# A change to a kernel

A Trainium2 kernel in raw Bass. Each change is traced through the code before it is run; then its result is given, and at the end why.

## The inputs

From the reference program:

~~~python
kernel_name = 'mk_gps_d1_gnn_r8_9b73bc'
~~~

The reference program's inputs, by name, type and shape:

~~~text
x: float32 [1250, 512]
src: int32 [21250]
dst: int32 [21250]
L0_gnn_gate_W: float32 [512, 4]
L0_gnn_gate_b: float32 [4]
L0_gnn_Wl: float32 [4, 2, 512, 512]
L0_gnn_bl: float32 [4, 2, 512]
L0_gnn_Wr: float32 [4, 2, 512, 512]
L0_mix_w_qkv: float32 [512, 1536]
L0_mix_w_out: float32 [512, 512]
L0_mix_b_out: float32 [512]
L0_ffn_gate_w: float32 [16, 512]
L0_ffn_expert_bias: float32 [16]
L0_ffn_shared_gate_up: float32 [1024, 512]
L0_ffn_shared_down: float32 [512, 512]
L0_ffn_expert_gate_up: float32 [16, 1024, 512]
L0_ffn_expert_down: float32 [16, 512, 512]
~~~

## The kernel

This version passes the check below. Parts that the changes do not touch are left out, as marked.

~~~python
import math
from contextlib import ExitStack
import concourse.bass as bass
from concourse import mybir
from concourse.alu_op_type import AluOpType as ALU
F32, F32R, BF16 = mybir.dt.float32, mybir.dt.float32r, mybir.dt.bfloat16
I16, I32, U32 = mybir.dt.int16, mybir.dt.int32, mybir.dt.uint32
ACT = mybir.ActivationFunctionType
AX = mybir.AxisListType
P = 128
N, D, E = 1250, 512, 21250
NT = math.ceil(N / P)
NP = NT * P
LAST = N - (NT - 1) * P
KD = D // P
# ... lines 16 to 18 left out
ET = math.ceil(E / P)
EFULL = E // P
ETAIL = E - EFULL * P
WIN = 32
NW = NP // WIN
VISITS = 6
LONG = 3 * NW
ETP = ET + VISITS
KEY = NP + WIN
WC = NT * WIN
# ... lines 29 to 32 left out
O_AFTER = {5: 0, 6: 1, 7: 2, 9: 3, 10: 4, 11: 5}
DEN = 72
# ... lines 35 to 42 stand in the diff
HP = 4
VW = 130
NE, TOPK, FF = 16, 3, 512
GU = 2 * FF
ROUTED = (TOPK * N + NE * P) // P
TILES = NT + ROUTED
ROW = 528
# ... lines 50 to 56 stand in the diff
LIVE_OF, LIVE_N = NE + 1, 2 * NE + 1
def program(nc, x, src, dst, gate_w, gate_b, wl, bl, wr, w_qkv, w_out, b_out, ffn_gate, ffn_bias,
# ... lines 59 to 61 left out
    def at(name, shape, dtype, offset):
# ... lines 63 to 65 left out
    def here(name, shape, dtype):
        n = size[dtype]
        for s in shape[1:]:
            n *= s
        t = at(name, shape, dtype, place[0])
        place[0] += (n + 31) // 32 * 32
        assert base + place[0] <= nc.sbuf_usable_end, (name, place[0])
        return t
    ident = here("ident", [P, P], F32)
    valid = here("valid", [P, NT], F32)
    coef = here("coef", [P, NT, GE], F32)
    inv_nat = here("inv_nat", [P, NT], F32)
    stats = here("stats", [P, NT, 6], F32)
# ... lines 79 to 85 stand in the diff
    pref4 = here("pref4", [P, NT, GE], F32)
    fill = here("fill", [P, ROW], F32)
    place[0] = X0 = (place[0] + 255) // 256 * 256
# ... lines 89 to 95 stand in the diff
    V0 = place[0]
    V = here("V", [P, NT, HP, VW], F32)
    QT = here("QT", [P, KD, NP], F32)
    W0 = place[0]
    WQKV = here("WQKV", [P, KD, 3 * D], F32)
    WO = [at(f"WO{s}", [P, KD, D], t, W0 + m * KD * D * 4)
# ... lines 102 to 131 left out
    ok = here("ok", [NW, 3, ET], F32)
    it_t = here("it_t", [NW, 2, ET], F32)
    lohi = here("lohi", [NW, 5], F32)
    row_f = here("row_f", [1, 3 * NW], F32)
    row_d = here("row_d", [1, NW], F32)
    place[0] = X0
# ... lines 138 to 143 stand in the diff
    AT0 = X0 + NT * D * 4 * 2 + KD * NP * 4
    place[0] = AT0
    hs = [[here(f"hs{s}{i}", [P, KD, P], F32R) for s in ("XH", "XL", "AH", "AL")] for i in range(2)]
    agt = [here(f"agt{s}", [P, KD, P], F32R) for s in "HL"]
# ... lines 148 to 150 left out
    XN_H = at("XN_H", [P, NT, D], F32R, R0)
# ... lines 152 to 171 left out
    aconv_low = here("aconv_low", [P, NT, P], F32R)
    aconv = [here(f"aconv{i}", [P, NT, P], F32R) for i in range(2)]
    upper4 = here("upper4", [P, P], F32)
    ones4 = here("ones4", [P, P], F32)
    cnt4 = here("cnt4", [P, 6, GE], F32)
# ... lines 177 to 183 stand in the diff
    ht = [here(f"ht{s}", [P, KD, P], F32R) for s in "HL"]
    GUW = [here(f"GUW{s}", [P, 2, KD, GU], F32R) for s in "HL"]
    DNW = [here(f"DNW{s}", [P, 2, KD, D], F32R) for s in "HL"]
    raw = here("raw", [P, WB, D], F32)
# ... lines 188 to 199 left out
    XR = here("XR", [P, NT, ROW], F32)
# ... lines 201 to 223 left out
    which = here("which", [P, 2, NE, NE], F32)
    upper = here("upper", [P, P], F32)
    ones2 = here("ones2", [P, P], F32)
    B = [ctx.enter_context(nc.psum_tensor(f"B{i}", [P, 512], F32)) for i in range(8)]
    counts = nc.dram_tensor("counts", [ROWS, AROW], F32, kind="Internal").ap()
    hidden = nc.dram_tensor("hidden", [ROWS, D], F32, kind="Internal").ap()
    chosen_ids = nc.dram_tensor("chosen_ids", [(GTILES + 2) * P, 16], U32, kind="Internal").ap()
    slots = nc.dram_tensor("slots", [(TILES + 1) * P, ROW], F32, kind="Internal").ap()
    def sem(name):
        return ctx.enter_context(nc.semaphore(name))
    ready = {n: sem(n) for n in (
# ... lines 235 to 238 left out
        "at_pe", "den_pe", "den_done", "at_factor", "at_whole", "at_h", "at_done", "wo_h", "wo_l", "o_pe", "o_done", "mix_setup",
# ... lines 240 to 248 stand in the diff
        "prep_pe", "prep_h", "prep_l", "xg_in", "xt_tpe", "xt_h", "xt_l", "gate_pe", "up_pe",
        "sig_done", "hid_done", "h_tpe", "ht_h", "ht_l", "dn_pe", "y_done", "y_added", "y_free", "meta_done",
        "t_chain", "xg_read", "waited",
# ... lines 252 to 257 stand in the diff
    def cols(n):
        return slice(n * P, (n + 1) * P)
    def wait_first(eng, name, value):
        eng.wait_ge(S[name], value)
        eng.sem_inc(S["waited"], 1)
# ... lines 263 to 269 left out
    def tile_counter(eng, name):
        count = eng.alloc_register(name)
        eng.reg_mov(count, 0)
        return count
    def tiles_before(eng, count, e):
        return eng.snap(count, min_val=e, max_val=GTILES - GE + e)
    def chosen_tiles(eng, count, e, n, tile, between=lambda: None):
        tile(tiles_before(eng, count, e), True)
        eng.reg_add(count, count, 1)
        between()
        with eng.If(n > 1):
# ... lines 281 to 288 stand in the diff
    def bank4(b):
        return B[b][:, :].rearrange("p (k n) -> p k n", k=KD)
    def live_experts(eng):
        return eng.value_load(nt_i[0:1, LIVE_N:LIVE_N + 1], min_val=TOPK, max_val=NE)
# ... lines 293 to 310 left out
    def _(sp):
# ... lines 312 to 315 left out
        sp.dma_start(X[0:LAST, NT - 1, :], x[(NT - 1) * P:N, :]).then_inc(x_in[-1], 16)
# ... lines 317 to 322 left out
                         t[EFULL * P:E].rearrange("(t p) -> t p", t=1)).then_inc(S["edge_in"], 16)
# ... lines 324 to 330 stand in the diff
            n = min(per, TILES + 1 - t)
# ... lines 332 to 336 left out
        def first_weights(e):
            for k, t in ((0, wr), (KD, wl)):
                sp.dma_start(W1R[:, k:k + KD, :], t[e, 0].rearrange("(k p) n -> p k n", p=P)).then_inc(S["w1_in"], 16)
        def second_weights(e):
            for k, t in ((0, wr), (KD, wl)):
# ... lines 342 to 348 stand in the diff
        sp.dma_start(out[(NT - 1) * P:N, :], X[0:LAST, NT - 1, :]).then_inc(S["x_out"], 16)
        sp.wait_ge(S["gm_made"], 1)
        row_bias(b1, 0, 0, "b1_in")
        row_bias(b2, 0, 1, "b2_in")
        sp.dma_start(chosen_ids.rearrange("(t p) c -> p t c", p=P), padid[:, :].unsqueeze(1).to_broadcast([P, GTILES + 2, 16]))\
# ... lines 354 to 360 stand in the diff
            for i in range(NT):
                sp.wait_ge(S["t_done"], e * NT + i + 1)
                if i == 0 and e > 0:
                    s, _ = tiles_of(sp, e)
                    wait_first(sp, "ow_in", s * 16)
                sp.dma_start(hidden[i * P:(i + 1) * P, :], tr[i % 2][:, :]).then_inc(t_out[i % 2], 16)
# ... lines 367 to 381 left out
        wait_first(sp, "ar_in", tiles_of(sp, GE - 1)[0] * 16 + 48)
        for r in range(WB // RB):
            w = sh_gu[r * RB * P:(r + 1) * RB * P, :] if r < 2 else sh_dn
            sp.dma_start(raw[:, r * RB:(r + 1) * RB, :], w.rearrange("(q p) d -> p q d", p=P)).then_inc(raw_in[r], 16)
        made = tiles_made(sp)
# ... lines 387 to 393 stand in the diff
        wait_first(sp, "y2_added", early * 16 + 16)
        for t0 in range(0, NT - 1, X_TILES):
            if t0 == X_TILES:
                wait_first(sp, "y2_added", made * 16 + 16)
            sp.dma_start(X[:, t0:t0 + X_TILES, :],
                         out[t0 * P:(t0 + X_TILES) * P, :].rearrange("(t p) d -> p t d", p=P)).then_inc(x_in[t0 // X_TILES], 16)
        sp.wait_ge(S["x_zero"], 2)
        sp.dma_start(X[0:LAST, NT - 1, :], out[(NT - 1) * P:N, :]).then_inc(x_in[-1], 16)
# ... lines 402 to 408 left out
        def next_rows():
# ... lines 410 to 412 left out
            sp.dma_start(xg[:, :], slots[bass.ds(g * P + P, P), :]).then_inc(S["xg_in"], 16)
# ... lines 414 to 422 left out
        for r in range(WB // RB):
            sp.wait_ge(S["prep_pe"], WB + (r + 1) * RB)
            raw_blocks(chosen, r)
        live_n = live_experts(sp)
        with sp.Fori(1, live_n - 1) as e:
# ... lines 428 to 430 left out
            for r in range(WB // RB):
                sp.wait_ge(S["prep_pe"], e * WB + (WB + (r + 1) * RB))
# ... lines 433 to 441 left out
    def _(pool):
        done = [0]
        def link(ins):
            done[0] += 1
            ins.then_inc(S["pool_chain"], 1)
            pool.wait_ge(S["pool_chain"], done[0])
# ... lines 448 to 454 left out
        link(pool.affine_select(out=ident[:, :], in_=ident[:, :], compare_op=ALU.not_equal, fill=1.0,
                                base=0, pattern=[[-1, P]], channel_multiplier=1))
        link(pool.memset(valid[:, :], 1.0))
        link(pool.affine_select(out=valid[:, :], in_=valid[:, :], compare_op=ALU.is_ge, fill=0.0,
                                base=N - 1, pattern=[[-P, NT]], channel_multiplier=-1))
# ... lines 460 to 488 left out
        link(pool.affine_select(out=heads[:, :, :, :], in_=heads[:, :, :, :], compare_op=ALU.is_ge, fill=0.0,
                                base=0, pattern=[[32 * P // 2, 3], [P, HP], [1, P]], channel_multiplier=-P // 2))
        link(pool.affine_select(out=heads[:, :, :, :], in_=heads[:, :, :, :], compare_op=ALU.is_ge, fill=0.0,
                                base=P // 2 - 1, pattern=[[-32 * P // 2, 3], [-P, HP], [-1, P]],
                                channel_multiplier=P // 2))
        pool.sem_inc(S["mix_setup"], 1)
        pool.wait_ge(S["o_pe"], NT)
        pool.wait_ge(S["at_ready"], 1)
# ... lines 497 to 500 left out
        link(pool.memset(upper4[:, :], 1.0))
# ... lines 502 to 508 stand in the diff
            for k in range(GSEL):
                pool.indirect_dma_start(
                    out=chosen_ids, out_offset=bass.IndirectOffsetOnAxis(ap=sl4_u[0:r, k, i:i + 1], axis=0),
# ... lines 512 to 516 left out
        def take(which, g):
            pool.tensor_copy(idx[which][:, :], gs[:, bass.ds(g, 1), 0]).then_inc(S["g_idx"], 1)
        def row_counts():
            pool.indirect_dma_start(
                out=arow[:, :], out_offset=None, in_=counts,
                in_offset=bass.IndirectOffsetOnAxis(ap=idx[0][:, 0:1], axis=0)).then_inc(S["ar_in"], 16)
        pool.wait_ge(S["gs_in"], 16)
        pool.wait_ge(S["x_out"], 32)
# ... lines 525 to 537 left out
        def own_rows(g, taken, stored=None):
            wait_first(pool, "owt_pe", g + 1)
            take(1, g)
            if stored is not None:
                for t in t_out:
                    pool.wait_ge(t, stored)
            wait_first(pool, "g_idx", taken)
            pool.indirect_dma_start(
# ... lines 546 to 557 stand in the diff
        row_counts()
        count = tile_counter(pool, "pool_chosen")
        for e in range(GE):
            _, n = tiles_of(pool, e)
            g = tiles_before(pool, count, e)
# ... lines 563 to 591 left out
        link(pool.affine_select(out=upper[:, :], in_=upper[:, :], compare_op=ALU.is_gt, fill=0.0,
                                base=0, pattern=[[1, P]], channel_multiplier=-1))
# ... lines 594 to 637 left out
        add_rows(pool.snap(tile_no, min_val=NT + TOPK, max_val=TILES))
    @block.scalar
    def _(act):
# ... lines 641 to 643 left out
        for i in range(NT):
            act.wait_ge(S["xt_pe"], i + 1)
            act.activation(XT[:, :, cols(i)], B[i % 2][:, :].rearrange("p (k n) -> p k n", k=KD),
                           ACT.Copy).then_inc(S["xt_done"], 1)
# ... lines 648 to 654 stand in the diff
            act.wait_ge(S["ft_relu"], n + 1)
# ... lines 656 to 666 left out
        for i in range(NT):
# ... lines 668 to 676 left out
            act.activation(V[:, i, :, 0:P], B[4 + i % 2][:, :].rearrange("p (h m) -> p h m", h=HP),
                           ACT.Copy).then_inc(S["v_done"], 1)
            window_pair(PAIR_AFTER_V[i])
        def at_high(n):
            (c, w), h = CHUNKS[n // HP], n % HP
            act.wait_ge(S["at_whole"], n + 1)
            act.activation(QH[:, h, c:c + w], expo[n % 3][:, 0:w], ACT.Copy).then_inc(S["at_h"], 1)
        act.wait_ge(S["wqkv_in"], 32)
        act.activation(WO[1][:, :, :], WO[0][:, :, :], ACT.Copy).then_inc(S["wo_h"], 1)
        window_pair(PAIR_AFTER_DEN)
        act.wait_ge(S["kv_pe"], HP)
        for n in range(NT):
            act.activation(XN_H[:, n, :], XN[:, n, :], ACT.Copy).then_inc(S["xn_h"], 1)
        for n in range(12):
# ... lines 691 to 694 left out
            act.activation(expo[n % 3][:, 0:w], B[2 + n % 2][:, 0:w], ACT.Copy).then_inc(S["at_factor"], 1)
# ... lines 696 to 698 left out
        def w1_high(e, k):
            act.wait_ge(S["w1_in"], e * 32 + 32)
            act.activation(W1[0][:, k, :], W1R[:, k, :], ACT.Copy).then_inc(S["w1_h"], 1)
        def w2_high(e, k):
            act.wait_ge(S["w2_in"], e * 32 + 32)
            act.activation(W2[0][:, k, :], W2R[:, k, :], ACT.Copy).then_inc(S["w2_h"], 1)
        def rows_high(u):
            if u >= 2:
                act.wait_ge(S["l1_pe"], u - 1)
            i = u % NT
# ... lines 709 to 732 stand in the diff
                act.wait_ge(S["ar_made"], NT)
# ... lines 734 to 737 left out
            if i >= 2:
# ... lines 739 to 779 stand in the diff
            act.activation(dest, bank4(PREP_BANKS[q % PRING]), ACT.Copy).then_inc(S["prep_h"], 1)
# ... lines 781 to 786 left out
        def logits_out(i):
            act.wait_ge(S["f_lg"], i + 1)
            act.activation(lgT[:, cols(i)], B[5][0:NE, 0:P], ACT.Copy).then_inc(S["f_lgdone"], 1)
        for i in range(NT):
# ... lines 791 to 795 left out
            act.activation(xft[i % 2][:, :, :], bank4(i % 2), ACT.Copy).then_inc(S["xt_done"], 1)
# ... lines 797 to 800 left out
        act.activation(xt[0][:, :, :], bank4(2), ACT.Copy).then_inc(S["xt_h"], 1)
# ... lines 802 to 804 left out
        def xt_high(n):
            act.wait_ge(S["xt_tpe"], n)
            act.activation(xt[0][:, :, :], bank4(2), ACT.Copy).then_inc(S["xt_h"], 1)
# ... lines 808 to 810 left out
        def rows(g):
# ... lines 812 to 814 left out
            act.activation(y[:, :], B[5][:, :], ACT.Copy, scale=y_gate[:, 0:1]).then_inc(S["y_done"], 1)
        def tile(e, first, shared_next=None):
            g = act.snap(tile_no, min_val=0, max_val=TILES - 1)
            par = (e + 1) & 1 if first else None
            def blocks(*qs):
                for q in qs if first else ():
                    wait_first(act, "prep_pe", e * WB + (WB + q + 1))
# ... lines 822 to 825 left out
                    act.activation(dest.rearrange("p o k n -> p (o k) n"), bank4(PREP_BANKS[q % PRING]),
                                   ACT.Copy).then_inc(S["prep_h"], 1)
# ... lines 828 to 834 left out
            act.activation(ht[0][:, :, :], bank4(2), ACT.Copy).then_inc(S["ht_h"], 1)
            act.reg_add(tile_no, tile_no, 1)
        experts(act, tile)
        rows(act.snap(tile_no, min_val=NT + TOPK, max_val=TILES))
    @block.vector
    def _(dve):
        done = [0]
        def link(ins):
            done[0] += 1
            ins.then_inc(S["chain"], 1)
            dve.wait_ge(S["chain"], done[0])
        def normalise_groups():
# ... lines 847 to 858 left out
            def rows(c):
# ... lines 860 to 935 left out
        def one_hots(slot, v, tile_col, window):
            dve.tensor_scalar(low1[:, slot, v, :], iota_low[:, :], lowT[:, tile_col], None, ALU.is_equal)
            return dve.tensor_scalar(key1[:, slot, v, :], iota_key[:, :], keyT[:, tile_col],
                                     neg_win[:, window], ALU.subtract, ALU.is_equal)
        def hot_pair(p):
            for w in (2 * p, 2 * p + 1):
# ... lines 942 to 944 left out
                for v in range(VISITS):
                    one_hots(w % 2, v, bass.ds(lo + v, 1), slice(w, w + 1)).then_inc(S["hot_ready"], 1)
# ... lines 947 to 1012 left out
        long = dve.value_load(bounds_i[0:1, LONG:LONG + 1], min_val=0, max_val=ETP)
        def windows_done():
            dve.wait_ge(S["win_done"], NW)
# ... lines 1016 to 1034 stand in the diff
            link(dve.memset(pref4[:, 0, :], 0.0))
            for i in range(1, NT):
# ... lines 1037 to 1039 left out
        def residual(i):
# ... lines 1041 to 1045 left out
            dve.tensor_tensor(X[:, i, :], X[:, i, :], B[4 + i % 2][:, :], ALU.add).then_inc(S["o_done"], 1)
# ... lines 1047 to 1065 left out
                gating[i]()
        def low_counts(i):
# ... lines 1068 to 1074 stand in the diff
        def w1_low(e, k):
            dve.wait_ge(S["w1_h"], e * K2 + k + 1)
            rest(W1[1][:, k, :], W1R[:, k, :], W1[0][:, k, :]).then_inc(S["w1_l"], 1)
        def w2_low(e, k):
            dve.wait_ge(S["w2_h"], e * K2 + k + 1)
            rest(W2[1][:, k, :], W2R[:, k, :], W2[0][:, k, :]).then_inc(S["w2_l"], 1)
        def rows_low(u):
# ... lines 1082 to 1084 left out
            rest(hs[i % 2][3][:, :, :], AXT[:, :, cols(i)], hs[i % 2][2][:, :, :]).then_inc(S["hs_l"], 1)
        def rows_out(i):
            dve.wait_ge(S["ag_tpe"], i + 1)
            dve.tensor_copy(AXT[:, :, cols(i)], bank4(i % 2)).then_inc(S["ag_done"], 1)
        def chosen_slots():
# ... lines 1090 to 1106 left out
            for k in range(GSEL):
                link(dve.tensor_tensor(tmp4[:, :, :], rank4[:, :, :], pick4[:, k, :, :], ALU.mult))
                link(dve.tensor_reduce(sl4[:, k, :], tmp4[:, :, :], AX.X, ALU.add))
# ... lines 1110 to 1128 stand in the diff
            dve.tensor_copy(rows[:, INV:INV + 1], inv_nat[:, i:i + 1])
            link(dve.tensor_copy(rows[:, COEF:COEF + GE], coef[:, i, :]))
            dve.sem_inc(S["ar_made"], 1)
# ... lines 1132 to 1141 left out
        dve.sem_inc(S["ep_read"], 1)
# ... lines 1143 to 1162 stand in the diff
            dve.wait_ge(S["b2_in"], 16 * (e + 1))
# ... lines 1164 to 1166 left out
        count = tile_counter(dve, "dve_chosen")
        for e in range(GE):
# ... lines 1169 to 1174 stand in the diff
                if u >= 2:
                    dve.wait_ge(t_out[i % 2], 16 * ((NT + u) // 2))
# ... lines 1177 to 1180 left out
                dve.wait_ge(S["gh_done"], u + 1)
# ... lines 1182 to 1195 stand in the diff
                dve.wait_ge(S["g_chain"], g * 2 + 2)
# ... lines 1197 to 1206 stand in the diff
            def next_weights():
# ... lines 1208 to 1214 stand in the diff
        for q in range(WB):
            dve.wait_ge(S["prep_h"], q + 1)
            pair = [w[:, 0, :, cols(q)] for w in GUW] if q < GU // P else [w[:, 0, :, cols(q - GU // P)] for w in DNW]
            low_part(pair[1], pair[0], bank4(PREP_BANKS[q % PRING]), "prep_l")
# ... lines 1219 to 1222 left out
        def gates(n, c, shared=None):
            def row(c0, c1):
# ... lines 1225 to 1249 left out
        def tile(e, first, shared_next=None):
# ... lines 1251 to 1253 left out
            def blocks(*qs):
                for q in qs if first else ():
                    dve.wait_ge(S["prep_h"], e * WB + (WB + q + 1))
# ... lines 1257 to 1314 left out
        def place():
            dve.wait_ge(S["f_rank"], 1)
            counts = B[3][:, NT * NE:(NT + 1) * NE]
# ... lines 1318 to 1349 left out
        gates(dve.snap(routed, min_val=TOPK + 1, max_val=ROUTED + 1), g * STEPS + STEPS - 1)
    @block.tensor
    def _(pe):
        def product(bank, pairs, start=True, stop=True):
# ... lines 1354 to 1445 left out
        def output_rows(i):
# ... lines 1447 to 1449 left out
            if i >= 2:
                pe.wait_ge(S["o_done"], i - 1)
# ... lines 1452 to 1465 left out
        long = pe.value_load(bounds_i[0:1, LONG:LONG + 1], min_val=0, max_val=ETP)
        with pe.If(long > 0):
            more = pe.alloc_register("pe_more")
            pe.reg_mov(more, 1)
            with pe.Fori(0, NW) as w:
                at = pe.value_load(bounds_i[0:1, bass.ds(w + NW, 1)], min_val=VISITS, max_val=ETP - 1)
                end = pe.value_load(bounds_i[0:1, bass.ds(w + 2 * NW, 1)], min_val=VISITS, max_val=ETP - 1)
                with pe.If(end > at):
                    with pe.Fori(at, end):
                        pe.wait_ge(S["lhot_ready"], pe.snap(more, min_val=1, max_val=NW * ET))
                        pe.matmul(B[6][:, 0:WC], low1[:, 0, 0, :], key1[:, 0, 0, :], start=True, stop=True)\
                            .then_inc(S["long_pe"], 1)
# ... lines 1478 to 1501 stand in the diff
                for m, part in enumerate((high, low)):
                    last = pe.matmul(bank, counts[:, a, :], part[:, a, :], start=not begun and a == 0 and m == 0,
                                     stop=stop and a == NT - 1 and m == 1, skip_group_check=True)
            return last
        def low_summed(bank, counts, high):
            for a in range(NT):
                last = pe.matmul(bank, counts[:, a, :], high[:, a, :], start=False, stop=False, skip_group_check=True)
            return last
        def transpose_rows_out(i):
# ... lines 1511 to 1513 left out
            for k in range(KD):
                last = pe.transpose(B[i % 2][:, cols(k)], tr[i % 2][:, cols(k)], ident[:, :])
            last.then_inc(S["ag_tpe"], 1)
# ... lines 1517 to 1526 stand in the diff
                pe.wait_ge(S["o_done"], NT - 1)
# ... lines 1528 to 1543 stand in the diff
                pe.wait_ge(S["gm_made"], 1)
# ... lines 1545 to 1550 left out
        def first_layer(e, i):
# ... lines 1552 to 1557 left out
            rows = hs[i % 2]
            for k in range(K2):
                if i == 0:
                    pe.wait_ge(S["w1_l"], e * K2 + k + 1)
# ... lines 1562 to 1571 left out
        def summed_product(g, e):
            pe.wait_ge(S["w2_l"], e * K2 + K2)
            pe.wait_ge(S["ep_read"], g + 1)
            pe.wait_ge(S["agt_l"], g + 1)
            second_layer(agt, KD, False)
        def own_product(g):
            pe.wait_ge(S["owt_l"], g + 2)
            second_layer(owt, 0, True).then_inc(S["pr_pe"], 1)
        def own_transposed(g):
            pe.wait_ge(S["ow_in"], g * 16 + 16)
# ... lines 1582 to 1607 stand in the diff
                    pe.wait_ge(S["t_done"], e * NT + NT - 1)
                def rows_there(a):
                    if first:
                        pe.wait_ge(S["gl_done"], e * NT + a + 1)
# ... lines 1612 to 1635 stand in the diff
            last.then_inc(S["prep_pe"], 1)
# ... lines 1637 to 1644 left out
        def shared_block(q):
            if q % RB == 0:
                pe.wait_ge(raw_in[q // RB], 16)
# ... lines 1648 to 1658 stand in the diff
            last = pe.transpose(B[2][:, k * NE:(k + 1) * NE], fg_raw[:, cols(k)], ident[0:NE, 0:NE])
# ... lines 1660 to 1668 left out
        def transpose_rows(n, shared=None):
            if shared is None:
                pe.wait_ge(S["xg_in"], n * 16)
            for k in range(KD):
                rows = xg[:, cols(k)] if shared is None else XR[:, shared, cols(k)]
# ... lines 1674 to 1698 left out
        def tile(e, first, shared_next=None):
            g = pe.snap(tile_no, min_val=0, max_val=TILES - 1)
            par = e & 1
            def blocks(r):
                for q in range(r * RB, (r + 1) * RB) if first else ():
                    if q % RB == 0:
                        pe.wait_ge(raw_in[r], e * 16 + 32)
                    pe.wait_ge(S["prep_l"], e * WB + (WB + q - PRING + 1))
# ... lines 1707 to 1724 left out
        pe.wait_ge(S["prep_l"], WB)
# ... lines 1726 to 1734 left out
        down(pe.snap(tile_no, min_val=NT + TOPK, max_val=TILES))
# ... lines 1736 to 1753 left out
~~~

## The check

Each version is built for the chip and then run in the instruction-level simulator with its race detector on. The run must end, and the outputs must be finite and agree with the reference within bounds. A version can fail by a data race, a semaphore race, a deadlock, NaN or inf, wrong values, a read of memory that it has not written, or a refusal by the build. The simulator fills memory that was never written with NaN and refuses most reads of bytes that still belong to an earlier tile.

## Change 1, to the kernel above

~~~diff
--- before.py
+++ after.py
@@ -35,8 +35,9 @@
 GE = 4
 GSEL = 2
 GTILES = (GSEL * N + GE * P) // P
-AROW = NP + 16
-INV, COEF = NP, NP + 1
+HALF = NP // 2
+AROW = HALF + 16
+INV, COEF = HALF, HALF + 1
 ROWS = N + P
 K2 = 2 * KD
 W2_AFTER = {4: (0,), 5: (1,), 6: (2, 3), 7: (4, 5), 8: (6, 7)}
@@ -50,7 +51,7 @@
 GCOL, SCOL, TCOL = D, D + 4, D + 8
 WB = GU // P + D // P
 RB = 4
-PREP_BANKS = (3, 4, 6, 7)
+PREP_BANKS = (6, 7, 3, 4)
 PRING = len(PREP_BANKS)
 SHARED_APART = 3
 DUMP = N
@@ -79,7 +80,6 @@
     mv = here("mv", [P, NT, 2], F32)
     rstd = here("rstd", [P, 4, NT], F32)
     bounds_i = here("bounds_i", [1, 3 * NW + 1], I32)
-    ident_r = here("ident_r", [P, P], F32R)
     gn_i = here("gn_i", [P, 2 * GE + 1], I32)
     pick4 = here("pick4", [P, 2, NT, GE], F32)
     M4 = here("M4", [P, NT + 1, GE], F32)
@@ -89,7 +89,7 @@
     X = here("X", [P, NT, D], F32)
     XN = here("XN", [P, NT, D], F32)
     XT = here("XT", [P, KD, NP], F32)
-    AT = here("AT", [P, NT, NP], I16)
+    AT = here("AT", [P, NT, NT, P], I16)
     R0 = place[0]
     XN_L = at("XN_L", [P, NT, D], F32R, X0 + NT * D * 4)
     K = here("K", [P, NT, D], F32)
@@ -138,6 +138,7 @@
     conv = here("conv", [P, NT, P], F32R)
     conv_low = here("conv_low", [P, NT, P], F32R)
     arow = here("arow", [P, AROW], F32)
+    cols16 = here("cols16", [P, NT, P], I16)
     agr = here("agr", [P, D], F32)
     own = here("own", [P, D], F32)
     assert place[0] <= X0 + NT * D * 4
@@ -177,7 +178,7 @@
     cnt4_i = here("cnt4_i", [P, GE], I32)
     rank4 = here("rank4", [P, NT, GE], F32)
     tmp4 = here("tmp4", [P, NT, GE], F32)
-    astage = [here(f"astage{i}", [P, AROW], F32) for i in range(2)]
+    rows16 = [here(f"rows16{i}", [P, AROW], F32) for i in range(2)]
     assert place[0] <= W20 + 2 * K2 * D * 4
     place[0] = X0 + NT * D * 4
     xt = [here(f"xt{s}", [P, KD, P], F32R) for s in "HL"]
@@ -240,9 +241,9 @@
         "hot_ready", "lhot_ready", "long_pe", "long_done", "at_ready", "win_pe", "win_done",
         "bias_added", "xn_h", "xn_l", "conv_done", "conv_l", "ag_low_pe", "ag_pe", "ag_inv", "ag_scaled", "ag_tpe", "ag_done",
         "gm_made", "gm_sel", "gm_rank", "gm_slots", "gs_fill", "gs_put", "gs_in",
-        "ar_pe", "ar_h", "ar_d", "ar_made", "x_out", "w1_in", "w2_in", "w1_h", "w1_l", "w2_h", "w2_l", "b1_in", "b2_in",
+        "ar_made", "x_out", "w1_in", "w2_in", "w1_h", "w1_l", "w2_h", "w2_l", "b1_in", "b2_in",
         "hs_h", "hs_l", "l1_pe", "t_done", "gh_done", "gl_done",
-        "ar_in", "ow_in", "cv_pe", "cv_h", "cv_d", "cv_l", "ag2_pe", "ag2_s", "agt_pe", "agt_h", "agt_l",
+        "ar_in", "ow_in", "cv_in", "cv_d", "cv_l", "ag2_pe", "ag2_s", "agt_pe", "agt_h", "agt_l",
         "owt_pe", "owt_h", "owt_l", "pr_pe", "ep_read", "ep_done", "meta_ok", "g_chain", "g_idx", "y2_added",
         "f_lg", "f_lgdone", "f_lgt", "f_aff", "f_sel", "f_rank", "f_slots", "f_ranked",
         "fill_made", "f_consts", "f_filled", "f_small", "f_placed", "fgt_pe", "fgt_done",
@@ -252,6 +253,7 @@
     )}
     x_in = [sem(f"x_in{i}") for i in range(NT // X_TILES + 1)]
     t_out = [sem(f"t_out{i}") for i in range(2)]
+    rt_in = [sem(f"rt_in{i}") for i in range(2)]
     raw_in = [sem(f"raw_in{i}") for i in range(WB // RB)]
     S = ready
     block = ctx.enter_context(nc.Block())
@@ -281,8 +283,8 @@
             with eng.Fori(1, n):
                 tile(eng.snap(count, min_val=e + 1, max_val=GTILES - GE + e), False)
                 eng.reg_add(count, count, 1)
-    def counts_banks():
-        return [(B[5][:, :], 0, 4), (B[6][:, :], 4, 4), (B[7][:, 0:2 * P], 8, 2)]
+    def counts_of(row):
+        return row[:, 0:HALF].bitcast(I16)
     def routed_tile(eng, count):
         eng.reg_add(count, count, 1)
         return eng.snap(count, min_val=1, max_val=ROUTED + 1)
@@ -324,7 +326,7 @@
         sp.dma_start(WQKV[:, :, :], w_qkv.rearrange("(k p) n -> p k n", p=P)).then_inc(S["wqkv_in"], 16)
         sp.wait_ge(S["fill_made"], 1)
         sp.dma_start(out[DUMP:DUMP + P, :], fill[:, 0:D]).then_inc(S["f_filled"], 16)
-        for r0, c0, c1, t in [(NP, 0, D, counts), (NP, D, 2 * D, counts), (NP, 2 * D, AROW, counts), (NP, 0, D, hidden)]:
+        for r0, c0, c1, t in [(NP, 0, D, counts), (NP, D, AROW, counts), (NP, 0, D, hidden)]:
             sp.dma_start(t[r0:ROWS, c0:c1], fill[0:ROWS - NP, 0:c1 - c0]).then_inc(S["gs_fill"], 16)
         per = 8
         for t in range(NT, TILES + 1, per):
@@ -342,7 +344,13 @@
                 sp.dma_start(W2R[:, k:k + KD, :], t[e, 1].rearrange("(k p) n -> p k n", p=P)).then_inc(S["w2_in"], 16)
         def row_bias(dest, e, m, name):
             sp.dma_start(dest[:, :], bl[e, m, :].partition_broadcast(P)).then_inc(S[name], 16)
+        def counts_rows(i):
+            sp.dma_start_transpose(counts_of(rows16[i % 2]).rearrange("p (a n) -> p a n", n=P),
+                                   AT[:, i, :, :].rearrange("p a n -> p (a n)")).then_inc(rt_in[i % 2], 16)
         sp.wait_ge(S["o_pe"], NT)
+        sp.wait_ge(S["at_ready"], 1)
+        counts_rows(0)
+        counts_rows(1)
         first_weights(0)
         sp.wait_ge(S["o_done"], NT)
         sp.dma_start(out[0:(NT - 1) * P, :].rearrange("(t p) d -> p t d", p=P), X[:, 0:NT - 1, :]).then_inc(S["x_out"], 16)
@@ -354,7 +362,10 @@
             .then_inc(S["gs_fill"], 16)
         for i in range(NT):
             sp.wait_ge(S["ar_made"], i + 1)
-            sp.dma_start(counts[i * P:(i + 1) * P, :], astage[i % 2][:, :]).then_inc(t_out[i % 2], 16)
+            sp.dma_start(counts[i * P:(i + 1) * P, :], rows16[i % 2][:, :]).then_inc(t_out[i % 2], 16)
+            if 1 <= i < NT - 1:
+                sp.wait_ge(t_out[(i + 1) % 2], 16 * ((i + 1) // 2))
+                counts_rows(i + 1)
         sp.wait_ge(S["gs_put"], 16 * NT * GSEL)
         sp.dma_start(gs[:, :, :], chosen_ids.rearrange("(t p) c -> p t c", p=P)).then_inc(S["gs_in"], 16)
         for e in range(GE):
@@ -387,7 +398,7 @@
         wait_first(sp, "pr_pe", made)
         sp.dma_start(fg_raw[:, :], ffn_gate).then_inc(S["f_small"], 16)
         sp.dma_start(fb[:, :], ffn_bias.partition_broadcast(P)).then_inc(S["f_small"], 16)
-        for name in ("cv_h", "cv_d", "meta_ok"):
+        for name in ("cv_d", "meta_ok"):
             sp.wait_ge(S[name], made + 1)
         wait_first(sp, "ar_in", made * 16 + 32)
         early = sp.value_load(gn_i[0:1, 2 * GE:2 * GE + 1], min_val=GE, max_val=GTILES)
@@ -502,7 +513,7 @@
         link(pool.affine_select(out=upper4[:, :], in_=upper4[:, :], compare_op=ALU.is_gt, fill=0.0,
                                 base=0, pattern=[[1, P]], channel_multiplier=-1))
         pool.sem_inc(S["gm_made"], 1)
-        pool.wait_ge(S["gs_fill"], 16 * 5)
+        pool.wait_ge(S["gs_fill"], 16 * 4)
         pool.wait_ge(S["gm_slots"], 1)
         for i in range(NT):
             r = P if i < NT - 1 else LAST
@@ -546,12 +557,12 @@
                 out=own[:, :], out_offset=None, in_=hidden,
                 in_offset=bass.IndirectOffsetOnAxis(ap=idx[1][:, 0:1], axis=0)).then_inc(S["ow_in"], 16)
         def next_counts(g, taken):
-            pool.wait_ge(S["cv_pe"], g + 2)
+            pool.wait_ge(S["cv_d"], g + 2)
             wait_first(pool, "meta_ok", g + 2)
             take(0, g + 2)
             wait_first(pool, "g_idx", taken)
             row_counts()
-        pool.wait_ge(S["cv_pe"], 1)
+        pool.wait_ge(S["cv_d"], 1)
         pool.wait_ge(S["meta_ok"], 1)
         take(0, 1)
         pool.wait_ge(S["g_idx"], 2)
@@ -648,7 +659,7 @@
         def window_pair(p):
             for w in (2 * p, 2 * p + 1):
                 act.wait_ge(S["win_pe"], w + 1)
-                act.activation(AT[:, :, w * WIN:(w + 1) * WIN],
+                act.activation(AT[:, w // (P // WIN), :, w % (P // WIN) * WIN:(w % (P // WIN) + 1) * WIN],
                                B[6 + w % 2][:, 0:WC].rearrange("p (a w) -> p a w", a=NT), ACT.Copy).then_inc(S["win_done"], 1)
         def below(dest, bank, n, done_sem):
             act.activation(dest, bank, ACT.Relu, scale=-1.0).then_inc(S["ft_relu"], 1)
@@ -709,24 +720,17 @@
             act.wait_ge(S["ag_done"], i + 1)
             act.activation(hs[i % 2][0][:, :, :], XT[:, :, cols(i)], ACT.Copy)
             act.activation(hs[i % 2][2][:, :, :], AXT[:, :, cols(i)], ACT.Copy).then_inc(S["hs_h"], 1)
-        def counts_high(g):
-            act.wait_ge(S["cv_pe"], g + 1)
-            for bank, a, n in counts_banks()[0:2]:
-                last = act.activation(conv[:, a:a + n, :], bank.rearrange("p (a n) -> p a n", n=P), ACT.Copy)
-            last.then_inc(S["cv_h"], 1)
+        def counts_columns(g):
+            if not (isinstance(g, int) and g == 0):
+                act.wait_ge(S["cv_d"], g)
+            wait_first(act, "ar_in", g * 16 + 16)
+            act.dma_start_transpose(cols16[:, :, :], counts_of(arow)).then_inc(S["cv_in"], 16)
         act.wait_ge(S["at_ready"], 1)
-        act.activation(ident_r[:, :], ident[:, :], ACT.Copy)
         for i in range(2):
             if i == 1:
                 act.wait_ge(S["at_done"], 12)
-            act.activation(aconv[i][:, :, :], AT[:, :, cols(i)], ACT.Copy).then_inc(S["conv_done"], 1)
+            act.activation(aconv[i][:, :, :], AT[:, i, :, :], ACT.Copy).then_inc(S["conv_done"], 1)
         for i in range(NT):
-            act.wait_ge(S["ar_pe"], i + 1)
-            if i >= 2:
-                act.wait_ge(t_out[i % 2], 16 * (i // 2))
-            for bank, a, n in counts_banks()[0:2]:
-                last = act.activation(astage[i % 2][:, a * P:(a + n) * P], bank, ACT.Copy)
-            last.then_inc(S["ar_h"], 1)
             if i >= 2:
                 w1_high(0, i - 2)
             if i == NT - 1:
@@ -739,41 +743,41 @@
                 act.wait_ge(S["ag_tpe"], i - 1)
             act.activation(tr[i % 2][:, :], B[3 + i % 2][:, :], ACT.Copy, scale=inv_nat[:, i:i + 1]).then_inc(S["ag_scaled"], 1)
             if i + 2 < NT:
-                act.activation(aconv[i % 2][:, :, :], AT[:, :, cols(i + 2)], ACT.Copy).then_inc(S["conv_done"], 1)
+                act.activation(aconv[i % 2][:, :, :], AT[:, i + 2, :, :], ACT.Copy).then_inc(S["conv_done"], 1)
         act.sem_inc(S["ag2_s"], 1)
         act.wait_ge(S["gm_slots"], 1)
-        def own_high(g):
+        def rows_back(g):
             act.wait_ge(S["owt_pe"], g + 2)
             act.activation(owt[0][:, :, :], bank4(4), ACT.Relu).then_inc(S["owt_h"], 1)
+            act.wait_ge(S["agt_pe"], g + 1)
+            act.activation(agt[0][:, :, :], bank4(3), ACT.Copy).then_inc(S["agt_h"], 1)
         def chosen_tile(g, first):
+            if not first:
+                rows_back(g - 1)
+            counts_columns(g + 1)
             act.wait_ge(S["ag2_pe"], g + 1)
             act.wait_ge(S["meta_ok"], g + 1)
             act.activation(agr[:, :], B[2][:, :], ACT.Copy, scale=metas[0][:, 0:1]).then_inc(S["ag2_s"], 1)
-            counts_high(g + 1)
-            if not first:
-                own_high(g - 1)
-            act.wait_ge(S["agt_pe"], g + 1)
-            act.activation(agt[0][:, :, :], bank4(3), ACT.Copy).then_inc(S["agt_h"], 1)
         count = tile_counter(act, "act_chosen")
         for e in range(GE):
             for i in range(NT):
                 u = e * NT + i
+                if e > 0 and i == 0:
+                    rows_back(tiles_before(act, count, e) - 1)
                 if u + 2 < GE * NT:
                     rows_high(u + 2)
                 act.wait_ge(S["t_done"], u + 1)
                 act.activation(GH[:, i, :], tr[i % 2][:, :], ACT.Relu).then_inc(S["gh_done"], 1)
-                if e > 0 and i == 0:
-                    own_high(tiles_before(act, count, e) - 1)
                 for k in W2_AFTER.get(i, ()):
                     w2_high(e, k)
                 if i == NT - 3 and e == 0:
-                    counts_high(0)
+                    counts_columns(0)
             _, n = tiles_of(act, e)
             def next_weights():
                 for k in range(K2 if e + 1 < GE else 0):
                     w1_high(e + 1, k)
             chosen_tiles(act, count, e, n, chosen_tile, next_weights)
-        own_high(tiles_before(act, count, GE) - 1)
+        rows_back(tiles_before(act, count, GE) - 1)
         for q in range(WB):
             act.wait_ge(S["prep_pe"], q + 1)
             dest = GUW[0][:, 0, :, cols(q)] if q < GU // P else DNW[0][:, 0, :, cols(q - GU // P)]
@@ -1016,19 +1020,21 @@
             with dve.If(long > 0):
                 more = dve.alloc_register("dve_more")
                 dve.reg_mov(more, 1)
-                with dve.Fori(0, NW) as w:
-                    at = dve.value_load(bounds_i[0:1, bass.ds(w + NW, 1)], min_val=VISITS, max_val=ETP - 1)
-                    end = dve.value_load(bounds_i[0:1, bass.ds(w + 2 * NW, 1)], min_val=VISITS, max_val=ETP - 1)
-                    with dve.If(end > at):
-                        with dve.Fori(at, end) as t:
-                            m = dve.snap(more, min_val=1, max_val=NW * ET)
-                            one_hots(0, 0, bass.ds(t, 1), bass.ds(w, 1)).then_inc(S["lhot_ready"], 1)
-                            dve.wait_ge(S["long_pe"], m)
-                            part = AT[:, :, bass.ds(w * WIN, WIN)]
-                            dve.tensor_tensor(part, part, B[6][:, 0:WC].rearrange("p (a w) -> p a w", a=NT), ALU.add)\
-                                .then_inc(S["long_done"], 1)
-                            dve.wait_ge(S["long_done"], m)
-                            dve.reg_add(more, more, 1)
+                with dve.Fori(0, NT) as i:
+                    for q in range(P // WIN):
+                        w = i * (P // WIN) + q
+                        at = dve.value_load(bounds_i[0:1, bass.ds(w + NW, 1)], min_val=VISITS, max_val=ETP - 1)
+                        end = dve.value_load(bounds_i[0:1, bass.ds(w + 2 * NW, 1)], min_val=VISITS, max_val=ETP - 1)
+                        with dve.If(end > at):
+                            with dve.Fori(at, end) as t:
+                                m = dve.snap(more, min_val=1, max_val=NW * ET)
+                                one_hots(0, 0, bass.ds(t, 1), bass.ds(w, 1)).then_inc(S["lhot_ready"], 1)
+                                dve.wait_ge(S["long_pe"], m)
+                                part = AT[:, bass.ds(i, 1), :, q * WIN:(q + 1) * WIN].rearrange("p o a w -> p (o a) w")
+                                dve.tensor_tensor(part, part, B[6][:, 0:WC].rearrange("p (a w) -> p a w", a=NT), ALU.add)\
+                                    .then_inc(S["long_done"], 1)
+                                dve.wait_ge(S["long_done"], m)
+                                dve.reg_add(more, more, 1)
             dve.sem_inc(S["at_ready"], 1)
         def expert_ranks():
             link(dve.tensor_tensor(M4[:, 0:NT, :], M4[:, 0:NT, :], valid[:, :].unsqueeze(2).to_broadcast([P, NT, GE]), ALU.mult))
@@ -1068,7 +1074,7 @@
             with dve.If(long > 0):
                 dve.wait_ge(S["conv_done"], i + 1)
                 dve.wait_ge(S["ag_low_pe"], i + 1)
-                dve.tensor_tensor(aconv_low[:, :, :], AT[:, :, cols(i)], aconv[i % 2][:, :, :].bitcast(F32), ALU.subtract)\
+                dve.tensor_tensor(aconv_low[:, :, :], AT[:, i, :, :], aconv[i % 2][:, :, :].bitcast(F32), ALU.subtract)\
                     .then_inc(S["conv_l"], 1)
         def rest(dest, source, high):
             return dve.tensor_tensor(dest, source, high.bitcast(F32), ALU.subtract)
@@ -1110,19 +1116,13 @@
             link(dve.tensor_copy(sl4_u[:, :, :], sl4[:, :, :]))
             dve.sem_inc(S["gm_slots"], 1)
         dve.wait_ge(S["o_pe"], NT)
-        for t in astage:
+        for t in rows16:
             link(dve.memset(t[:, INV:AROW], 0.0))
         for i in range(NT):
-            rows = astage[i % 2]
+            rows = rows16[i % 2]
             low_counts(i)
-            dve.wait_ge(S["ar_pe"], i + 1)
-            if i >= 2:
-                dve.wait_ge(t_out[i % 2], 16 * (i // 2))
-            for bank, a, n in counts_banks()[2:3]:
-                dve.tensor_copy(rows[:, a * P:(a + n) * P], bank).then_inc(S["ar_d"], 1)
-            dve.wait_ge(S["ar_d"], i + 1)
-            dve.wait_ge(S["ar_h"], i + 1)
-            link(dve.tensor_reduce(inv_nat[:, i:i + 1], rows[:, 0:NP], AX.X, ALU.add))
+            dve.wait_ge(rt_in[i % 2], 16 * (i // 2 + 1))
+            link(dve.tensor_reduce(inv_nat[:, i:i + 1], counts_of(rows), AX.X, ALU.add))
             link(dve.tensor_scalar(inv_nat[:, i:i + 1], inv_nat[:, i:i + 1], 1.0, None, ALU.max))
             link(dve.reciprocal(inv_nat[:, i:i + 1], inv_nat[:, i:i + 1]))
             dve.sem_inc(S["ag_inv"], 1)
@@ -1143,20 +1143,21 @@
         dve.wait_ge(S["ar_in"], 16)
         dve.tensor_copy(metas[0][:, :], arow[:, INV:AROW]).then_inc(S["meta_ok"], 1)
         link(dve.memset(metas[1][:, :], 0.0))
-        def counts_rest(g):
-            dve.wait_ge(S["cv_pe"], g + 1)
-            for bank, a, n in counts_banks()[2:3]:
-                dve.tensor_copy(conv[:, a:a + n, :], bank.rearrange("p (a n) -> p a n", n=P)).then_inc(S["cv_d"], 1)
+        def counts_taken(g):
+            if not (isinstance(g, int) and g == 0):
+                dve.wait_ge(S["ag2_pe"], g)
+            wait_first(dve, "cv_in", g * 16 + 16)
             with dve.If(long > 0):
-                dve.wait_ge(S["cv_h"], g + 1)
-                dve.wait_ge(S["cv_d"], g + 1)
-                for bank, a, n in counts_banks():
-                    last = rest(conv_low[:, a:a + n, :], bank.rearrange("p (a n) -> p a n", n=P), conv[:, a:a + n, :])
-                last.then_inc(S["cv_l"], 1)
-        def own_low(g):
+                dve.tensor_copy(conv_low[:, :, :], cols16[:, :, :]).then_inc(S["cv_l"], 1)
+                dve.wait_ge(S["cv_l"], g * 2 + 1)
+                rest(conv_low[:, :, :], cols16[:, :, :], conv_low[:, :, :]).then_inc(S["cv_l"], 1)
+            dve.tensor_copy(conv[:, :, :], cols16[:, :, :]).then_inc(S["cv_d"], 1)
+        def rows_rest(g):
             dve.wait_ge(S["owt_h"], g + 1)
             dve.scalar_tensor_tensor(owt[1][:, :, :], bank4(4), 0.0, owt[0][:, :, :].bitcast(F32),
                                      op0=ALU.max, op1=ALU.subtract).then_inc(S["owt_l"], 1)
+            dve.wait_ge(S["agt_h"], g + 1)
+            rest(agt[1][:, :, :], bank4(3), agt[0][:, :, :]).then_inc(S["agt_l"], 1)
         def epilogue(g, e, meta_at):
             dve.wait_ge(S["pr_pe"], g + 1)
             dve.wait_ge(S["y2_added"], g * 16 + 16)
@@ -1169,6 +1170,8 @@
             _, n = tiles_of(dve, e)
             for i in range(NT):
                 u = e * NT + i
+                if e > 0 and i == 0:
+                    rows_rest(tiles_before(dve, count, e) - 1)
                 dve.wait_ge(S["l1_pe"], u + 1)
                 if i == 0:
                     dve.wait_ge(S["b1_in"], 16 * (e + 1))
@@ -1182,14 +1185,14 @@
                 dve.scalar_tensor_tensor(GL[:, i, :], tr[i % 2][:, :], 0.0, GH[:, i, :].bitcast(F32),
                                          op0=ALU.max, op1=ALU.subtract).then_inc(S["gl_done"], 1)
                 if e > 0 and i == 0:
-                    own_low(tiles_before(dve, count, e) - 1)
                     epilogue(tiles_before(dve, count, e) - 1, e - 1, 1)
                 for k in W2_AFTER.get(i, ()):
                     w2_low(e, k)
                 if i == NT - 3 and e == 0:
-                    counts_rest(0)
+                    counts_taken(0)
             def chosen_tile(g, first):
-                counts_rest(g + 1)
+                if not first:
+                    rows_rest(g - 1)
                 dve.tensor_copy(metas[2][:, :], metas[1][:, :]).then_inc(S["g_chain"], 1)
                 dve.wait_ge(S["g_chain"], g * 2 + 1)
                 dve.tensor_copy(metas[1][:, :], metas[0][:, :]).then_inc(S["g_chain"], 1)
@@ -1197,10 +1200,7 @@
                 dve.wait_ge(S["ag2_s"], g + 2)
                 dve.wait_ge(S["ar_in"], g * 16 + 32)
                 dve.tensor_copy(metas[0][:, :], arow[:, INV:AROW]).then_inc(S["meta_ok"], 1)
-                if not first:
-                    own_low(g - 1)
-                dve.wait_ge(S["agt_h"], g + 1)
-                rest(agt[1][:, :, :], bank4(3), agt[0][:, :, :]).then_inc(S["agt_l"], 1)
+                counts_taken(g + 1)
                 if not first:
                     epilogue(g - 1, e, 2)
                     dve.wait_ge(S["ep_done"], g)
@@ -1208,7 +1208,7 @@
                 for k in range(K2 if e + 1 < GE else 0):
                     w1_low(e + 1, k)
             chosen_tiles(dve, count, e, n, chosen_tile, next_weights)
-        own_low(tiles_before(dve, count, GE) - 1)
+        rows_rest(tiles_before(dve, count, GE) - 1)
         epilogue(tiles_before(dve, count, GE) - 1, GE - 1, 1)
         def low_part(dest_l, dest_h, bank, done_sem):
             return dve.tensor_tensor(dest_l, bank, dest_h.bitcast(F32), ALU.subtract).then_inc(S[done_sem], 1)
@@ -1478,24 +1478,6 @@
                         pe.reg_add(more, more, 1)
         for i in range(O_AFTER[11] + 1, NT):
             output_rows(i)
-        def count_rows(i):
-            def one(counts, a, stop):
-                bank, a0, _ = next(b for b in counts_banks() if b[1] <= a < b[1] + b[2])
-                return pe.matmul(bank[:, cols(a - a0)], counts[:, a, :], ident_r[:, :],
-                                 start=counts is not aconv_low and a == a0, stop=stop, skip_group_check=True)
-            pe.wait_ge(S["conv_done"], i + 1)
-            if i >= 1:
-                pe.wait_ge(S["ar_h"], i)
-                pe.wait_ge(S["ar_d"], i)
-            for a in range(NT - 1):
-                one(aconv[i % 2], a, False)
-            with pe.If(long > 0):
-                pe.wait_ge(S["conv_l"], i + 1)
-                for a in range(NT):
-                    last = one(aconv_low, a, False)
-                if i == 0:
-                    last.then_inc(S["ag_low_pe"], 1)
-            one(aconv[i % 2], NT - 1, True).then_inc(S["ar_pe"], 1)
         def summed(bank, counts, high, low, begun=False, between=lambda a: None, stop=True, parts=range(NT)):
             for a in parts:
                 between(a)
@@ -1517,10 +1499,7 @@
         pe.wait_ge(S["xn_l"], NT)
         pe.sem_inc(S["ag_low_pe"], 1)
         for i in range(NT):
-            if i == 0:
-                pe.wait_ge(S["conv_done"], 1)
-            else:
-                count_rows(i)
+            pe.wait_ge(S["conv_done"], i + 1)
             if i >= 2:
                 pe.wait_ge(S["ag_scaled"], i - 1)
             if i == 1:
@@ -1528,16 +1507,10 @@
             bank = B[3 + i % 2][:, :]
             summed(bank, aconv[i % 2], XN_H, XN_L, parts=range(NT - 1))
             with pe.If(long > 0):
-                if i == 0:
-                    pe.wait_ge(S["conv_l"], 1)
-                    low_summed(bank, aconv_low, XN_H)
-                else:
-                    low_summed(bank, aconv_low, XN_H).then_inc(S["ag_low_pe"], 1)
+                pe.wait_ge(S["conv_l"], i + 1)
+                low_summed(bank, aconv_low, XN_H).then_inc(S["ag_low_pe"], 1)
             summed(bank, aconv[i % 2], XN_H, XN_L, begun=True, parts=(NT - 1,)).then_inc(S["ag_pe"], 1)
-            if i == 0:
-                pe.wait_ge(S["o_done"], NT)
-                count_rows(0)
-            else:
+            if i >= 1:
                 transpose_rows_out(i - 1)
             if i == 2:
                 pe.wait_ge(S["gm_sel"], 1)
@@ -1582,26 +1555,26 @@
             for k in range(KD):
                 last = pe.transpose(B[4][:, cols(k)], own[:, cols(k)], ident[:, :])
             last.then_inc(S["owt_pe"], 1)
-        def counts_back(g):
-            pe.wait_ge(S["ar_in"], g * 16 + 16)
-            for a in range(NT):
-                bank, a0, _ = next(b for b in counts_banks() if b[1] <= a < b[1] + b[2])
-                last = pe.transpose(bank[:, cols(a - a0)], arow[:, cols(a)], ident[:, :])
-            last.then_inc(S["cv_pe"], 1)
+        def sum_transposed(g):
+            pe.wait_ge(S["ag2_s"], g + 2)
+            for k in range(KD):
+                last = pe.transpose(B[3][:, cols(k)], agr[:, cols(k)], ident[:, :])
+            last.then_inc(S["agt_pe"], 1)
         count = tile_counter(pe, "pe_chosen")
         for e in range(GE):
             _, n = tiles_of(pe, e)
             for i in range(NT):
+                if i == 0 and e > 0:
+                    own_transposed(tiles_before(pe, count, e) - 1)
+                    sum_transposed(tiles_before(pe, count, e) - 1)
                 first_layer(e, i)
                 if i == 0 and e > 0:
-                    own_transposed(tiles_before(pe, count, e) - 1)
                     summed_product(tiles_before(pe, count, e) - 1, e - 1)
                     own_product(tiles_before(pe, count, e) - 1)
-                if i == NT - 3 and e == 0:
-                    pe.wait_ge(S["ar_made"], NT)
-                    counts_back(0)
             def chosen_tile(g, first):
-                pe.wait_ge(S["cv_h"], g + 1)
+                if not first:
+                    own_transposed(g - 1)
+                    sum_transposed(g - 1)
                 pe.wait_ge(S["cv_d"], g + 1)
                 pe.wait_ge(S["ag2_s"], g + 1)
                 if first:
@@ -1612,24 +1585,16 @@
                 summed(B[2][:, :], conv, GH, GL, between=rows_there, parts=range(NT - 1))
                 with pe.If(long > 0):
                     pe.wait_ge(S["gl_done"], e * NT + NT)
-                    pe.wait_ge(S["cv_l"], g + 1)
+                    pe.wait_ge(S["cv_l"], g * 2 + 2)
                     low_summed(B[2][:, :], conv_low, GH)
                 summed(B[2][:, :], conv, GH, GL, begun=True, between=rows_there, parts=(NT - 1,)).then_inc(S["ag2_pe"], 1)
-                counts_back(g + 1)
                 if not first:
-                    own_transposed(g - 1)
                     summed_product(g - 1, e)
-                pe.wait_ge(S["ag2_s"], g + 2)
-                for k in range(KD):
-                    last = pe.transpose(B[3][:, cols(k)], agr[:, cols(k)], ident[:, :])
-                last.then_inc(S["agt_pe"], 1)
-                if not first:
                     own_product(g - 1)
             chosen_tiles(pe, count, e, n, chosen_tile)
         last_tile = tiles_before(pe, count, GE) - 1
         own_transposed(last_tile)
-        summed_product(last_tile, GE - 1)
-        own_product(last_tile)
+        sum_transposed(last_tile)
         def weight_block(q):
             for k in range(KD):
                 last = pe.transpose(B[PREP_BANKS[q % PRING]][:, cols(k)], raw[:, q, cols(k)], ident[:, :])
@@ -1648,11 +1613,11 @@
             if q >= PRING:
                 pe.wait_ge(S["prep_l"], q - PRING + 1)
             weight_block(q)
-        wait_first(pe, "cv_h", last_tile + 2)
-        wait_first(pe, "cv_d", last_tile + 2)
-        with pe.If(long > 0):
-            wait_first(pe, "cv_l", last_tile + 2)
-        for q in range(WB):
+        for q in range(2):
+            shared_block(q)
+        summed_product(last_tile, GE - 1)
+        own_product(last_tile)
+        for q in range(2, WB):
             shared_block(q)
         pe.wait_ge(S["f_small"], 32)
         for k in range(KD):
~~~

### Trace

1. Hunks in order, without judgement.
 - Constants: `AROW` 1296→656, `INV` 640, `COEF` 641; `PREP_BANKS` becomes (6,7,3,4).
 - SBUF: `ident_r` is removed; `AT` becomes [P,NT,NT,P] I16; `cols16` is added; `astage` becomes `rows16`.
 - Semaphores: `ar_pe/ar_h/ar_d/cv_pe/cv_h` go; `cv_in` and `rt_in[2]` come.
 - `counts_of` is an I16 view of 640 fp32 columns.
 - SP: the fill of `counts` is two DMAs; `counts_rows` transposes `AT` into `rows16`; the end wait drops `cv_h`.
 - Pool: `gs_fill` 16*4; `cv_pe` waits become `cv_d`.
 - ACT: `AT` indexing, `counts_columns`, `rows_back`.
 - DVE: long loop re-nested, `counts_taken`, `rows_rest`.
 - PE: `count_rows` and `counts_back` are removed, `sum_transposed` is added, and two `shared_block` calls come before the last product.

2. Space. `arow` goes from 1296*4 = 5184 to 2624 bytes and `cols16` takes 10*128*2 = 2560. The sum is 5184, so `assert place[0] <= X0 + NT * D * 4` sees the same total. `rows16` shrinks and `ident_r` frees 512 bytes. 2624 is 82*32, so the 32-byte packing is kept.

3. Index layout. Old `AT[p,a,dst]`; new `AT[p,i,a,n]` with dst = 128i+n. Window w=0 writes i=0, columns 0:32; w=5 writes i=1, 32:64; w=39 writes i=9, 96:128. `AT[:, i, :, :]` is [P,10,128], matching `aconv`. In the long loop w = 4i+q walks 0..39 in PE's order, and merging a dimension of size one in `"p o a w -> p (o a) w"` is legal. It unrolls four pairs of `value_load`; the printed code shows no register limit, so that remains a small doubt.

4. Transposes. `counts_rows(i)` gives rows16[n,a,p] = AT[p,i,a,n], the row of destination n over sources 128a+p. `counts_columns` gives cols16[p,a,slot] = arow[slot,128a+p], the layout `conv` needs. The dtype is 2 bytes, there are 128 partitions, the destination is SBUF and the issuers are SP and ACT, all of which the Trainium skill's DMA page allows. That page warns that transposes from two streams corrupt each other. Can SP's and ACT's overlap? ACT's first waits `ar_in` 16, which follows `gs_in`. SP loads `gs` only after `ar_made` NT in its own loop, and DVE raises `ar_made` 10 only after `rt_in` of tiles 8 and 9. They cannot overlap.

5. Do int16 pairs inside fp32 tensors become NaN? The DMAs move them without a cast, as fp32 elements in `counts` and `arow`, and the compute view is `counts_of`; such an element is NaN or inf only if its high half has a magnitude part of at least 0x7F80 = 32640, and no count exceeds E = 21250. The reduction is I16 in, fp32 out. Closed.

6. `rows16` ring. SP issues tiles 0 and 1 first. At i=1 it waits `t_out[0]` 16*1 and issues tile 2; at i=8, `t_out[1]` 16*4 and tile 9. DVE waits `rt_in[i % 2]` at 16*(i//2+1): 16,16,32,...,80. One DMA is in flight per semaphore. DVE's old `t_out` wait went, but its write of `INV` for tile i follows `rt_in`, which follows SP's `t_out` wait. The memset of `INV:AROW` touches bytes 2560 on, and the transpose 0:2560. Ordered.

7. Start of `counts_rows(0)`: SP waits `o_pe` NT and `at_ready`. `at_ready` follows `windows_done` and every `long_done`, so `AT` is complete. `rows16` lies where DVE already writes after `o_pe` alone and Pool places `upper4` after the same two waits. The region's other tenants are partly in left-out lines; nothing printed contradicts.

8. Who overwrites `AT` while SP still reads it? `AT0` = X0+61440, and `hs` and `agt` start there. ACT at i = NT-1 waits `ar_made` NT, which implies all ten transposes. The `rows_high(0)` call itself is in left-out lines; this wait is the printed guard for it.

9. Does that wait close a cycle? DVE tile 9 needs `rt_in` (SP only) and, in the long case, `conv_done` 10 (ACT i=7) and `ag_low_pe` 10. The latter is 1 at the start plus PE trips 0..8, each now incrementing. No cycle. PE waits `conv_done` i+1, which ACT supplies at 1, 2, then i+3 in its trip i. The removed `o_done` NT guarded bank 5; bank 4, used by trip 1, is guarded by `o_done` NT-1.

10. `gs_fill`: two for `counts`, one for `hidden`, one for `padid`: four, matching 16*4. Widths are 512 and 144, both within `fill`'s 528.

11. Chosen-tile ring. g=0: ACT waits `ar_in` 16, transposes, `cv_in` 16; DVE waits it, writes `conv`, `cv_d` 1. Pool waits `cv_d` 1 and `meta_ok` 1, then reloads `arow` for tile 1. In tile g ACT waits `cv_d` g+1 and `ar_in` 16(g+2), so `cols16` is free and `arow` holds g+1. DVE waits `ag2_pe` g+1 before rewriting `conv` and `conv_low`. `cv_l` rises twice per tile; DVE waits 2g+1 and PE 2g+2. At the end SP waits `cv_d` made+1 and `ar_in` made*16+32, matching rows 0..made+1. Every wait has its increment.

12. Order across engines in tile g. PE does `own_transposed(g-1)`, `sum_transposed(g-1)`, product g, then the second layer of g-1. ACT does `rows_back(g-1)`, the transpose for g+1, then the scaling of g. DVE does `rows_rest(g-1)`, metas, counts g+1, epilogue g-1. Product g needs `cv_d` g+1 from DVE's tile g-1; the transpose of g+1 needs Pool's reload after that same `cv_d`. Pool's exact loop is left out, but `cv_d` g+2 comes just after `meta_ok` g+2 and before epilogue g-1, so nothing later is demanded of it. At an expert boundary PE does the two transposes of g-1 before `first_layer(e,0)`, and ACT and DVE do `rows_back` and `rows_rest` of g-1 before they take up its result, which that work does not need; the second layer and the epilogue of g-1 come after `first_layer(e,0)`.

13. Banks 3 and 4. `sum_transposed(g-1)` rewrites bank 3 after PE waited `agt_l` in `summed_product(g-2)`; bank 4 is covered by `owt_l` in `own_product`. `agr` is rewritten only after ACT's `agt_pe` wait. Ordered.

14. The riskiest tail: `shared_block(0)` and `(1)` now precede `summed_product(last_tile)`. Can ACT's high parts overwrite `agt` or the weights that product reads? ht ends at X0+28672, so `GUW[0]` is 28672..61440, and its half 0 ends at 45056. That is below `hs` and `agt`, at 61440 and up; `XT` is 40960..61440, and its readers ended with the last `hs`. DVE writes `GUW[1]`, from 61440, only after `epilogue`, which waits `pr_pe`. Blocks 0 and 1 use banks 6 and 7, which the changed count path no longer touches; blocks 2 and 3 use 3 and 4 after `agt_l` and `owt_l`. Block 2's `prep_pe` follows the product in PE order. Closed.

15. Later fixed uses such as `B[3]` for the ranks against the permuted order: `pe.wait_ge(S["prep_l"], WB)` exists, but the place of the rank matmuls is left out, so this stays unverified.

16. Weighing: no certain fault was found. The residual risks are the re-nested loop's registers, left-out aliases of `rows16`, and bank 3 in the routing phase. The riskiest new access is the early `GUW[0]` write, closed by its address range and by `dve.wait_ge(S["pr_pe"], g + 1)` ahead of the low parts. The forecast is a pass.

Verdict before the run: it passes the check (chance of passing: 77 in 100).

### Result

The version passed the check. It also gave the right result on a Trainium2 chip.

## Why change 1 passed

A near version failed with a semaphore race:

~~~text
SemaphoreRace: DVE (I-6940) waits for semaphore $168 rt_in >= 16, which can be met by SP (I-244) (incremented it to 16) and also by SP (I-245) (incremented it to 32): on hardware the wait may pass after either.
~~~

From that version to this one (the hunks that bear on the fault; 3 others are left out):

~~~diff
--- before.py
+++ after.py
@@ -242,5 +242,5 @@
         "bias_added", "xn_h", "xn_l", "conv_done", "conv_l", "ag_low_pe", "ag_pe", "ag_inv", "ag_scaled", "ag_tpe", "ag_done",
         "gm_made", "gm_sel", "gm_rank", "gm_slots", "gs_fill", "gs_put", "gs_in",
-        "rt_in", "ar_made", "x_out", "w1_in", "w2_in", "w1_h", "w1_l", "w2_h", "w2_l", "b1_in", "b2_in",
+        "ar_made", "x_out", "w1_in", "w2_in", "w1_h", "w1_l", "w2_h", "w2_l", "b1_in", "b2_in",
         "hs_h", "hs_l", "l1_pe", "t_done", "gh_done", "gl_done",
         "ar_in", "ow_in", "cv_in", "cv_d", "cv_l", "ag2_pe", "ag2_s", "agt_pe", "agt_h", "agt_l",
@@ -254,4 +254,5 @@
     x_in = [sem(f"x_in{i}") for i in range(NT // X_TILES + 1)]
     t_out = [sem(f"t_out{i}") for i in range(2)]
+    rt_in = [sem(f"rt_in{i}") for i in range(2)]
     raw_in = [sem(f"raw_in{i}") for i in range(WB // RB)]
     S = ready
@@ -346,5 +347,5 @@
         def counts_rows(i):
             sp.dma_start_transpose(counts_of(rows16[i % 2]).rearrange("p (a n) -> p a n", n=P),
-                                   AT[:, i, :, :].rearrange("p a n -> p (a n)")).then_inc(S["rt_in"], 16)
+                                   AT[:, i, :, :].rearrange("p a n -> p (a n)")).then_inc(rt_in[i % 2], 16)
         sp.wait_ge(S["o_pe"], NT)
         sp.wait_ge(S["at_ready"], 1)
@@ -1121,5 +1122,5 @@
             rows = rows16[i % 2]
             low_counts(i)
-            dve.wait_ge(S["rt_in"], (i + 1) * 16)
+            dve.wait_ge(rt_in[i % 2], 16 * (i // 2 + 1))
             link(dve.tensor_reduce(inv_nat[:, i:i + 1], counts_of(rows), AX.X, ALU.add))
             link(dve.tensor_scalar(inv_nat[:, i:i + 1], inv_nat[:, i:i + 1], 1.0, None, ALU.max))
~~~

The likeliest place to break is the new pair of transposes that SP issues back to back, `counts_rows(0)` and `counts_rows(1)`, which can both be in flight when DVE first waits to read `rows16`. What keeps it right is one semaphore per slot: `.then_inc(rt_in[i % 2], 16)` with `dve.wait_ge(rt_in[i % 2], 16 * (i // 2 + 1))`. Tile i+2 is issued only after `t_out` of tile i. That store waits `ar_made` i+1, which DVE raises after its `rt_in` wait, so each semaphore has one DMA in flight.

The near version raised a single `S["rt_in"]` and waited `(i + 1) * 16`. Its message names that pair: I-244 brings the count to 16 and I-245 to 32, and DVE's wait for 16 can be met by either. I-244 and I-245 are likely the transposes of tiles 0 and 1.

The deciding rule is in the message. The Trainium skill's DMA page states it too: two DMAs in flight on one semaphore can fill its count before the first has landed, so each slot needs its own. By that page the near version could read a stale `rows16` on a chip; not run there.

The trace in hindsight. Step 6 decided it: it recounted the `rt_in` thresholds (16, 16, 32, up to 80) and stated "One DMA is in flight per semaphore", the property the near version lacked. Steps 7, 8, 12 and 15 rested partly on left-out lines: other tenants of the `rows16` region, the call of `rows_high(0)`, Pool's loop, and the rank matmuls beside the permuted `PREP_BANKS`. The pass settles, for this check's run, those and the register doubt in step 3, since the build accepted the loop. It does not show whether the long branch ran. The chip's right result is a separate run.

To carry over. When a change issues two DMAs back to back into a two-slot ring, check that each slot has its own completion semaphore and that the slot's next DMA is ordered after the wait on the previous one.
